# A change to a kernel

A Trainium2 kernel in raw Bass. Each change is traced through the code before it is run; then its result is given, and at the end why.

## The inputs

From the reference program:

~~~python
kernel_name = 'mk_conv_preact_d1_conv_nhwc256_90a124'
_drawn_inputs = setup_inputs
def setup_inputs(seed: int = 0):
    np.random.seed(seed)
    _w = jnp.asarray
    def _rec_inputs():
        import jax
        import jax.numpy as jnp
        _gk = jax.random.key(seed)
        x = -0.0003929 + 0.9999 * jax.random.normal(jax.random.fold_in(_gk, 1), (16, 64, 64, 256), jnp.float32)
        return x
    x = _rec_inputs()
    def _L0_conv_setup():
        import jax, jax.numpy as jnp
        import numpy as np
        B, H, W, C = (16, 64, 64, 256)
        key = jax.random.key(seed)
        k1, k2, k3 = jax.random.split(key, 3)
        x = jax.random.normal(k1, (B, H, W, C), dtype=jnp.float32)
        W_qkv = jax.random.normal(k2, (C, 3 * C), dtype=jnp.float32) / np.sqrt(C)
        W_out = jax.random.normal(k3, (C, C), dtype=jnp.float32) / np.sqrt(C)
        b_out = jnp.zeros((C,), dtype=jnp.float32)
        return {'x': x, 'W_qkv': W_qkv, 'W_out': W_out, 'b_out': b_out}
    _L0_conv_all = _L0_conv_setup()
    _L0_conv_in = {k: v for k, v in _L0_conv_all.items() if k in ('W_qkv', 'W_out', 'b_out', )}
    del _L0_conv_all
    return {
        "x": x,
        "L0_conv_W_qkv": _L0_conv_in["W_qkv"],
        "L0_conv_W_out": _L0_conv_in["W_out"],
        "L0_conv_b_out": _L0_conv_in["b_out"],
    }
def setup_inputs(seed=0):
    import zlib
    import numpy as np
    out = dict(_drawn_inputs(seed))
    spreads = {'L0_conv_b_out': (0.0, 0.1)}
    factors = {}
    for name, (base, spread) in spreads.items():
        noise = np.random.default_rng([zlib.crc32(name.encode()), seed]).standard_normal(out[name].shape)
        drawn = base * np.exp(spread * noise) if base else spread * noise
        out[name] = jnp.asarray(drawn.astype(out[name].dtype))
    for name, factor in factors.items():
        out[name] = (out[name] * factor).astype(out[name].dtype)
    return out
~~~

## The kernel

This version passes the check below. Parts that the changes do not touch are left out, as marked.

~~~python
from contextlib import ExitStack
import concourse.bass as bass
from concourse import mybir
ALU = mybir.AluOpType
ACT = mybir.ActivationFunctionType
AX_X = mybir.AxisListType.X
F32 = mybir.dt.float32
F32R = mybir.dt.float32r
P = 128
GROUPS = 32
EPS = 1e-5
TILES = 4
CH = TILES * P
NCH = 8
HALF = NCH // 2
# ... lines 16 to 18 left out
E_SLOTS = 4
S_SLOTS = 4
O_SLOTS = 4
def build(nc: bass.Bass, xt: bass.AP, xn: bass.AP, w: bass.AP, b_out: bass.AP, out: bass.AP):
    B, _, _, CB, _ = xt.shape
    C = CB * P
# ... lines 25 to 30 left out
    with ExitStack() as ctx:
        def sb(name, shape, dt=F32):
            return ctx.enter_context(nc.sbuf_tensor(name, shape, dt))
        def psum(name, shape):
            return ctx.enter_context(nc.psum_tensor(name, shape, F32))
        def sem(name):
            return ctx.enter_context(nc.semaphore(name))
        XT = NCH + len(DOUBLED)
        xt_hi = sb("xt_hi", [P, XT, CB, CH], F32R)
        with nc.sbuf_tensor("xt_raw", [P, XT, CB, CH], F32) as xt_raw:
            pass
        xt_lo = sb("xt_lo", [P, XT, CB, CH], F32R)
        with nc.sbuf_tensor("e_raw", [P, NCH, TILES, C], F32) as e_raw:
            pass
        e_lo = sb("e_lo", [P, NCH, TILES, C], F32R)
        e_hi = sb("e_hi", [P, E_SLOTS, TILES, C], F32R)
        x_hi = sb("x_hi", [P, X_SLOTS, TILES, C + 2], F32R)
        with nc.sbuf_tensor("x_raw", [P, X_SLOTS, TILES, C], F32) as x_raw:
            pass
        x_lo = sb("x_lo", [P, X_SLOTS, TILES, C], F32R)
        xs = sb("xs", [P, S_SLOTS, CH])
        with nc.sbuf_tensor("w_setup", [P, 2, CB, C], F32) as w_setup:
            pass
        o_stage = sb("o_stage", [P, O_SLOTS, CH])
        wv_t, wo = w_setup[:, 0], w_setup[:, 1]
        wk = sb("wk", [P, CB, C])
        wk_hi = sb("wk_hi", [P, CB, C], F32R)
        wk_lo = sb("wk_lo", [P, CB, C], F32R)
        wq_t = sb("wq_t", [P, CB, C])
        wq_r = sb("wq_r", [P, CB, C])
        wvo = sb("wvo", [P, CB, C])
        wvo_r = sb("wvo_r", [P, CB, C])
        wq_sum = sb("wq_sum", [P, C])
        b_col = sb("b_col", [P, CB])
        ones = sb("ones", [P, P])
        zero_eye = sb("zero_eye", [P, 3 * P])
        ident = zero_eye[:, P:2 * P]
# ... lines 68 to 75 stand in the diff
        m_hi = sb("m_hi", [P, CB, C], F32R)
        m_lo = sb("m_lo", [P, CB, C], F32R)
        bn = sb("bn", [P, CB, NCH, 6])
        mv = sb("mv", [P, CB, 2])
        dev = sb("dev", [P, CB])
        var2 = sb("var2", [P, CB])
        var_eps = sb("var_eps", [P, CB])
        neg_mean = sb("neg_mean", [P, 2, CB])
        rstd = sb("rstd", [P, 2, CB])
        m_blk = sb("m_blk", [P, 2, CB])
        wait_holder = sb("wait_holder", [P, 1])
        m_all = sb("m_all", [P, CB])
        dm = sb("dm", [P, 2, CB])
        alpha = sb("alpha", [P, 2, CB])
        z0 = sb("z0", [P, CB])
        z = sb("z", [P, CB])
        rz = sb("rz", [P, CB])
        b_mean = sb("b_mean", [P, CB])
        bias = sb("bias", [P, CB])
        ps_k = psum("ps_k", [P, 2, 2, 2 * C])
# ... lines 96 to 101 stand in the diff
        xs_loaded = [sem(f"xs_loaded{s}") for s in range(S_SLOTS)]
        stored = [sem(f"stored{s}") for s in range(O_SLOTS)]
        filled = sem("filled")
        consts_ready = sem("consts_ready")
        setup_ps = sem("setup_ps")
        setup_sb = sem("setup_sb")
        bn_done = sem("bn_done")
        mv_ready = sem("mv_ready")
        mean_ps = sem("mean_ps")
        mean_read = sem("mean_read")
        var2_ready = sem("var2_ready")
        var_ps = sem("var_ps")
        var_eps_ready = sem("var_eps_ready")
        rstd_ready = sem("rstd_ready")
        wk_hi_ready = sem("wk_hi_ready")
        wk_ready = sem("wk_ready")
        wvo_r_ready = sem("wvo_r_ready")
        xt_hi_ready = sem("xt_hi_ready")
        xt_lo_ready = sem("xt_lo_ready")
        x_hi_ready = sem("x_hi_ready")
        x_lo_ready = sem("x_lo_ready")
# ... lines 123 to 133 stand in the diff
        alpha_ready = sem("alpha_ready")
        sub_done = sem("sub_done")
        e_ready = sem("e_ready")
        e_hi_ready = sem("e_hi_ready")
        e_lo_ready = sem("e_lo_ready")
        g_ps = sem("g_ps")
        acc0_ready = sem("acc0_ready")
        z0_ready = sem("z0_ready")
        z_ready = sem("z_ready")
        rz_ready = sem("rz_ready")
        wq_r_ready = sem("wq_r_ready")
# ... lines 145 to 168 left out
        def _(sp):
            def row(ap, n):
                return ap[bass.ds(n, 1)].rearrange("a p n -> (a p) n")
            def load_xt(b, parity, j):
                sp.dma_start(xt_raw[:, slot(j, parity)].rearrange("p c n -> p (c n)"),
                             row(xt_chunks, b * NCH + j)).then_inc(xt_loaded[j], 16)
            def load_x(b, j):
                sp.dma_start(x_raw[:, j % X_SLOTS].rearrange("p t c -> p (t c)"),
                             row(xn_chunks, b * NCH + j)).then_inc(x_loaded[j % X_SLOTS], 16)
            def load_xs(b, q):
                src = xt_halves[bass.ds(b * NCH + q // CB, 1)][:, :, q % CB, :].rearrange("a p n -> (a p) n")
                sp.dma_start(xs[:, q % S_SLOTS, :], src).then_inc(xs_loaded[q % S_SLOTS], 16)
            def store(b, u, h):
                sp.wait_ge(o_ready, b * (CB * NCH) + CB * u + h + 1)
                q = CB * u + h
                sp.dma_start(row(out_halves, b * (NCH * CB) + EMIT_ORDER[u] * CB + h),
# ... lines 185 to 192 stand in the diff
            for j in DOUBLED:
                sp.wait_ge(bn_done, CB * (j + 1))
                sp.wait_ge(xt_hi_ready, j + 1)
                load_xt(1, 1, j)
            for q in range(S_SLOTS):
                load_xs(1, q)
            for q in range(S_SLOTS, CB * NCH):
                sp.wait_ge(bn_done, NCH * CB + q - S_SLOTS + 1)
                load_xs(1, q)
            def period(b, parity, more, more2):
                for j in range(X_SLOTS, NCH):
                    sp.wait_ge(g_ps, b * NCH + (j - X_SLOTS + 1))
                    load_x(b, j)
                if more2:
                    for q in range(S_SLOTS):
                        sp.wait_ge(bn_done, b * (NCH * CB) + 2 * NCH * CB - S_SLOTS + q + 1)
                        load_xs(b + 2, q)
                if more:
                    for j in range(X_SLOTS):
                        sp.wait_ge(g_ps, b * NCH + (j + NCH - X_SLOTS + 1))
                        load_x(b + 1, j)
                for u, j in enumerate(EMIT_ORDER):
                    if more2 or (more and j not in DOUBLED):
                        sp.wait_ge(e_ps, b * (CB * NCH) + CB * u + CB)
# ... lines 217 to 222 left out
                    if more2 and u < 6:
                        for q in range(S_SLOTS + 2 * u, S_SLOTS + 2 * u + 2):
                            sp.wait_ge(bn_done, b * (NCH * CB) + 2 * NCH * CB + q - S_SLOTS + 1)
                            load_xs(b + 2, q)
            images(sp, period)
            for s in stored:
                sp.wait_ge(s, 16 * B * NCH * CB // O_SLOTS)
        @block.gpsimd
        def _(pool):
            nc.gpsimd.memset(ones[:], 1.0).then_inc(consts_ready, 1)
            nc.gpsimd.memset(neg_half[:], -0.5).then_inc(consts_ready, 1)
            nc.gpsimd.memset(x_hi[:].bitcast(F32)[:, :, :, C:C + 2], 1.0).then_inc(consts_ready, 1)
            nc.gpsimd.memset(zero_eye[:], 0.0).then_inc(filled, 1)
            pool.wait_ge(filled, 1)
            nc.gpsimd.affine_select(out=ident, in_=ident, compare_op=ALU.not_equal, fill=1.0, base=0,
                                    pattern=[[-1, P]], channel_multiplier=1).then_inc(consts_ready, 1)
# ... lines 239 to 244 left out
            nc.gpsimd.affine_select(out=g3, in_=g3, compare_op=ALU.is_ge, fill=0.0, base=GC - 1,
                                    pattern=[[GC, P // GC], [0, GC]], channel_multiplier=-1).then_inc(consts_ready, 1)
# ... lines 247 to 250 left out
                s = slot(j, parity)
                nc.gpsimd.tensor_tensor(xt_lo[:, s], xt_raw[:, s], xt_hi[:, s].bitcast(F32),
                                        ALU.subtract).then_inc(xt_lo_ready, 1)
            def x_low(b, j):
                pool.wait_ge(x_hi_ready, b * NCH + (j + 1))
                s = j % X_SLOTS
                nc.gpsimd.tensor_tensor(x_lo[:, s], x_raw[:, s], x_hi[:, s, :, 0:C].bitcast(F32),
                                        ALU.subtract).then_inc(x_lo_ready, 1)
            def rstd_of(b, parity):
                pool.wait_ge(var_eps_ready, b + 1)
                nc.gpsimd.tensor_tensor(rstd[:, parity], var_eps[:], neg_half[:], ALU.pow).then_inc(rstd_ready, 1)
# ... lines 262 to 267 stand in the diff
                x_low(0, j)
            def period(b, parity, more, more2):
                if more:
                    for j in DOUBLED:
                        xt_low(b + 1, 1 - parity, j)
                x_low(b, 4)
                if more:
                    rstd_of(b + 1, 1 - parity)
                for j in range(5, NCH):
                    x_low(b, j)
                if more:
# ... lines 279 to 285 left out
        def _(pe):
            def k_mm(parity, j, t, ws, xs_, c, start, stop):
                return nc.tensor.matmul(ps_k[:, j % 2, t // 2, (t % 2) * C:(t % 2 + 1) * C],
# ... lines 289 to 291 left out
            def keys_high(b, parity, j, t0, t1):
                if t0 == 0:
                    pe.wait_ge(xt_hi_ready, b * NCH + (j + 1))
                    if j == 0:
                        pe.wait_ge(wk_ready, b + 1)
                    if j >= 2:
                        pe.wait_ge(max_done, b * (2 * NCH) + (2 * j - 2))
# ... lines 299 to 304 left out
                for t in range(t0, t1):
                    for c in range(CB):
                        last = k_mm(parity, j, t, 0, 1, c, False, c == CB - 1)
                    if t % 2 == 1:
                        last.then_inc(k_ps, 1)
            def keys(b, parity, j):
                keys_high(b, parity, j, 0, TILES)
                keys_low(b, parity, j, 0, TILES)
            def keys_tiles(b, parity, j, t0, t1):
                for t in range(t0, t1):
                    keys_high(b, parity, j, t, t + 1)
# ... lines 316 to 330 stand in the diff
                pe.wait_ge(mv_ready, b + 1)
                nc.tensor.matmul(ps_k[:, 1, 0, 0:CB], grp[:], mv[:, :, 0], start=True, stop=True).then_inc(mean_ps, 1)
            def stats_var(b):
                pe.wait_ge(var2_ready, b + 1)
                nc.tensor.matmul(ps_k[:, 1, 1, 0:CB], grp[:], var2[:], start=True, stop=True).then_inc(var_ps, 1)
            def gather_high(b, j):
                pe.wait_ge(e_hi_ready, b * NCH + (j + 1))
                if j == 0:
                    pe.wait_ge(sub_done, b * NCH + HALF)
                if j == HALF and not (isinstance(b, int) and b == 0):
                    pe.wait_ge(o_ready, b * (CB * NCH))
                pe.wait_ge(x_lo_ready, b * NCH + (j + 1))
                for t in range(TILES):
                    for d in range(CB):
                        w_ = e_hi[:, j % E_SLOTS, t, d * P:(d + 1) * P]
                        nc.tensor.matmul(ps_g[j // HALF][:, d, 0:C + 2], w_, x_hi[:, j % X_SLOTS, t, :],
                                         start=(j % HALF == 0 and t == 0), stop=False, skip_group_check=True)
                        nc.tensor.matmul(ps_g[j // HALF][:, d, 0:C], w_, x_lo[:, j % X_SLOTS, t, :],
                                         start=False, stop=False, skip_group_check=True)
            def gather_low(b, j):
                pe.wait_ge(e_lo_ready, b * NCH + (j + 1))
                for t in range(TILES):
                    for d in range(CB):
                        last = nc.tensor.matmul(ps_g[j // HALF][:, d, 0:C + 2], e_lo[:, j, t, d * P:(d + 1) * P],
                                                x_hi[:, j % X_SLOTS, t, :], start=False,
                                                stop=(j % HALF == HALF - 1 and t == TILES - 1),
                                                skip_group_check=True)
                last.then_inc(g_ps, 1)
            def gather(b, j):
                gather_high(b, j)
                gather_low(b, j)
            def combine_u(b):
                pe.wait_ge(wq_r_ready, b * CB + CB)
                for c in range(CB):
                    for d in range(CB):
                        if c == 0:
                            pe.wait_ge(acc_ready, b * CB + (d + 1))
                        last = nc.tensor.matmul(ps_g0[:, c, 0:C], acc[:, d, c * P:(c + 1) * P], wq_r[:, d, :],
                                                start=(d == 0), stop=(d == CB - 1))
                    last.then_inc(u_ps, 1)
            def combine_m(b):
                pe.wait_ge(wvo_r_ready, b + 1)
                pe.wait_ge(u_ready, b + 1)
                for i in range(CB):
                    for c in range(CB):
                        last = nc.tensor.matmul(ps_g0[:, i, 0:C], u_sb[:, c, i * P:(i + 1) * P], wvo_r[:, c, :],
                                                start=(c == 0), stop=(c == CB - 1))
                    last.then_inc(m_ps, 1)
            def bias_sum(b, parity):
                pe.wait_ge(m_full_ready, b + 1)
                for h in range(CB):
                    for c in range(CB):
                        last = nc.tensor.matmul(ps_g0[:, 0, h:h + 1], m_full[:, c, h * P:(h + 1) * P],
# ... lines 384 to 386 left out
            def emit_high(b, parity, u, h):
                if u > 0:
                    pe.wait_ge(o_ready, b * (CB * NCH) + (CB * (u - 1) + h + 1))
                elif h == 0:
                    pe.wait_ge(m_hi_ready, b + 1)
                s = slot(EMIT_ORDER[u], parity)
                for n, x_ in enumerate((xt_hi, xt_lo)):
                    for c in range(CB):
                        nc.tensor.matmul(ps_e[:, h, :], m_hi[:, c, h * P:(h + 1) * P], x_[:, s, c, :],
                                         start=(n == 0 and c == 0), stop=False, skip_group_check=True)
            def emit_low(b, parity, u, h):
                if u == 0 and h == 0:
                    pe.wait_ge(m_lo_ready, b + 1)
                s = slot(EMIT_ORDER[u], parity)
                for c in range(CB):
                    last = nc.tensor.matmul(ps_e[:, h, :], m_lo[:, c, h * P:(h + 1) * P], xt_hi[:, s, c, :],
                                            start=False, stop=(c == CB - 1), skip_group_check=True)
                last.then_inc(e_ps, 1)
            def emit(b, parity, u):
                for h in range(CB):
# ... lines 407 to 413 stand in the diff
                                            start=(e == 0), stop=(e == CB - 1))
            last.then_inc(setup_ps, 1)
# ... lines 416 to 424 stand in the diff
                    turn_max(0, 0)
                elif j == 5:
                    spread_max(0, 0)
            def period(b, parity, more, more2):
# ... lines 429 to 445 stand in the diff
                    keys_tiles(n, np_, 0, 0, 4)
                combine_u(b)
                if more:
                    keys_tiles(n, np_, 1, 0, 2)
# ... lines 450 to 460 stand in the diff
                    if more:
                        if u == 5:
                            keys_high(n, np_, 4, 0, TILES)
                            turn_max(n, 0)
                            keys_low(n, np_, 4, 0, TILES)
                            spread_max(n, 0)
                        else:
                            keys(n, np_, u - 1)
                    emit(b, parity, u)
                if more:
                    keys(n, np_, 7)
            images(pe, period)
        @block.scalar
        def _(act):
            def xt_high(b, parity, j):
                act.wait_ge(xt_loaded[j], b * 16 + 16)
                s = slot(j, parity)
                nc.scalar.activation(xt_hi[:, s], xt_raw[:, s], ACT.Copy).then_inc(xt_hi_ready, 1)
            def x_high(b, j):
                act.wait_ge(x_loaded[j % X_SLOTS], b * 32 + 16 * (j // X_SLOTS) + 16)
                s = j % X_SLOTS
                nc.scalar.activation(x_hi[:, s, :, 0:C], x_raw[:, s], ACT.Copy).then_inc(x_hi_ready, 1)
            def keys_out(b, j, h):
                act.wait_ge(k_ps, b * (2 * NCH) + (2 * j + h + 1))
                nc.scalar.activation(e_raw[:, j, 2 * h:2 * h + 2, :].rearrange("p t c -> p (t c)"),
# ... lines 486 to 497 stand in the diff
            def wvo_scaled(b, parity):
                act.wait_ge(rstd_ready, b + 1)
                for c in range(CB):
                    last = nc.scalar.activation(wvo_r[:, c, :], wvo[:, c, :], ACT.Copy,
                                                scale=rstd[:, parity, c:c + 1])
                last.then_inc(wvo_r_ready, 1)
            def wk_high(b, parity):
                act.wait_ge(rstd_ready, b + 1)
                for c in range(CB):
                    last = nc.scalar.activation(wk_hi[:, c, :], wk[:, c, :], ACT.Copy, scale=rstd[:, parity, c:c + 1])
                last.then_inc(wk_hi_ready, 1)
            def wq_scaled(b):
                act.wait_ge(rz_ready, b + 1)
                for d in range(CB):
                    nc.scalar.activation(wq_r[:, d, :], wq_t[:, d, :], ACT.Copy,
                                         scale=rz[:, d:d + 1]).then_inc(wq_r_ready, 1)
            def emit(b, u):
                for h in range(CB):
                    act.wait_ge(e_ps, b * (CB * NCH) + (CB * u + h + 1))
                    if u == 0 and h == 0:
                        act.wait_ge(bias_ready, b + 1)
                    q = CB * u + h
                    if not (isinstance(b, int) and b == 0 and q < O_SLOTS):
                        act.wait_ge(stored[q % O_SLOTS], b * (16 * NCH * CB // O_SLOTS) + 16 * (q // O_SLOTS))
                    nc.scalar.activation(o_stage[:, q % O_SLOTS, :], ps_e[:, h, :], ACT.Identity,
# ... lines 523 to 549 stand in the diff
                keys_out(b, 7, 1)
                if more:
# ... lines 552 to 564 stand in the diff
                    x_high(n, 0)
                    keys_out(n, 0, 1)
                    x_high(n, 1)
                    keys_out(n, 1, 0)
                    x_high(n, 2)
                    keys_out(n, 1, 1)
                    x_high(n, 3)
                emit(b, 0)
                emit(b, 1)
                if more:
                    xt_high(n, np_, 2)
                emit(b, 2)
                if more:
                    xt_high(n, np_, 3)
                    keys_out(n, 2, 0)
                    keys_out(n, 2, 1)
                    xt_high(n, np_, 4)
                emit(b, 3)
                if more:
                    keys_out(n, 3, 0)
                    keys_out(n, 3, 1)
                    xt_high(n, np_, 5)
                emit(b, 4)
                if more:
                    keys_out(n, 4, 0)
# ... lines 590 to 611 stand in the diff
        def _(dve):
            def bn_first(j):
                dve.wait_ge(xt_loaded[j], 16)
                for c in range(CB):
                    nc.vector.bn_stats(bn[:, c, j, :], xt_raw[:, j, c, :]).then_inc(bn_done, 1)
            def bn_half(b, q):
                dve.wait_ge(xs_loaded[q % S_SLOTS], b * (16 * NCH * CB // S_SLOTS) - 16 * NCH * CB // S_SLOTS
                            + 16 * (q // S_SLOTS) + 16)
                if q == 0:
                    dve.wait_ge(mv_ready, b)
                nc.vector.bn_stats(bn[:, q % CB, q // CB, :], xs[:, q % S_SLOTS, :]).then_inc(bn_done, 1)
            def bn_sum(b):
                dve.wait_ge(bn_done, b * (NCH * CB) + NCH * CB)
                nc.vector.memset(wait_holder[:], 0.0)
                for c in range(CB):
                    last = nc.vector.bn_aggr(mv[:, c, :], bn[:, c, :, :].rearrange("p k s -> p (k s)"))
                last.then_inc(mv_ready, 1)
            def mean_of(b, parity):
                dve.wait_ge(mean_ps, b + 1)
                nc.vector.tensor_tensor(dev[:], mv[:, :, 0], ps_k[:, 1, 0, 0:CB], ALU.subtract)
                nc.vector.tensor_scalar(neg_mean[:, parity, :], ps_k[:, 1, 0, 0:CB], -1.0, None,
                                        ALU.mult).then_inc(mean_read, 1)
                dve.wait_ge(mean_read, b + 1)
                for c in range(CB):
                    last = nc.vector.tensor_scalar(var2[:, c:c + 1], dev[:, c:c + 1], dev[:, c:c + 1], mv[:, c, 1:2],
                                                   ALU.mult, ALU.add)
                last.then_inc(var2_ready, 1)
            def var_of(b):
                dve.wait_ge(var_ps, b + 1)
                nc.vector.tensor_scalar(var_eps[:], ps_k[:, 1, 1, 0:CB], EPS, None, ALU.add).then_inc(var_eps_ready, 1)
            def wk_low(b, parity):
                dve.wait_ge(wk_hi_ready, b + 1)
                for c in range(CB):
                    last = nc.vector.scalar_tensor_tensor(out=wk_lo[:, c, :], in0=wk[:, c, :],
                                                          scalar=rstd[:, parity, c:c + 1],
                                                          in1=wk_hi[:, c, :].bitcast(F32),
                                                          op0=ALU.mult, op1=ALU.subtract)
# ... lines 649 to 680 stand in the diff
                for d in range(CB):
                    last = nc.vector.tensor_scalar(dm[:, :, d], m_blk[:, :, d], m_all[:, d:d + 1], None, ALU.subtract)
                last.then_inc(dm_ready, 1)
            def shift(b, j):
                blk = j // HALF
                src = (ps_g0, ps_k[:, 0])[blk]
                if j % HALF == 0:
                    dve.wait_ge(bc_ps, b * 2 + (blk + 1))
                nc.vector.tensor_tensor(e_raw[:, j], e_raw[:, j],
# ... lines 690 to 696 stand in the diff
                dve.wait_ge(g_ps, b * NCH + HALF)
                dve.wait_ge(alpha_ready, b + 1)
                nc.vector.tensor_tensor(z0[:], ps_g0[:, :, C], alpha[:, 0, :], ALU.mult).then_inc(z0_ready, 1)
                for d in range(CB):
                    last = nc.vector.tensor_scalar(acc[:, d, :], ps_g0[:, d, 0:C], alpha[:, 0, d:d + 1], None, ALU.mult)
                last.then_inc(acc0_ready, 1)
            def take_second(b):
                dve.wait_ge(g_ps, b * NCH + NCH)
                dve.wait_ge(z0_ready, b + 1)
                for d in range(CB):
                    last = nc.vector.scalar_tensor_tensor(out=z[:, d:d + 1], in0=ps_e[:, d, C:C + 1],
                                                          scalar=alpha[:, 1, d:d + 1], in1=z0[:, d:d + 1],
                                                          op0=ALU.mult, op1=ALU.add)
# ... lines 710 to 713 left out
                for d in range(CB):
                    nc.vector.scalar_tensor_tensor(out=acc[:, d, :], in0=ps_e[:, d, 0:C], scalar=alpha[:, 1, d:d + 1],
                                                   in1=acc[:, d, :], op0=ALU.mult, op1=ALU.add).then_inc(acc_ready, 1)
# ... lines 717 to 721 left out
            def take_u(b, parity):
                for c in range(CB):
                    dve.wait_ge(u_ps, b * CB + (c + 1))
                    last = nc.vector.scalar_tensor_tensor(out=u_sb[:, c, :], in0=wq_sum[:],
                                                          scalar=neg_mean[:, parity, c:c + 1], in1=ps_g0[:, c, 0:C],
                                                          op0=ALU.mult, op1=ALU.add)
                last.then_inc(u_ready, 1)
            def take_m(b, parity):
                for i in range(CB):
                    dve.wait_ge(m_ps, b * CB + (i + 1))
                    last = nc.vector.scalar_tensor_tensor(out=m_hi[:, i, :], in0=ps_g0[:, i, 0:C],
                                                          scalar=rstd[:, parity, i:i + 1], in1=eye[i],
                                                          op0=ALU.mult, op1=ALU.add)
                last.then_inc(m_hi_ready, 1)
                for i in range(CB):
                    last = nc.vector.scalar_tensor_tensor(out=m_full[:, i, :], in0=ps_g0[:, i, 0:C],
                                                          scalar=rstd[:, parity, i:i + 1], in1=eye[i],
                                                          op0=ALU.mult, op1=ALU.add)
# ... lines 740 to 743 left out
            def bias_of(b):
                dve.wait_ge(bias_ps, b + 1)
                dve.wait_ge(b_mean_ready, b + 1)
                if not (isinstance(b, int) and b == 0):
                    dve.wait_ge(o_ready, b * (CB * NCH))
                nc.vector.tensor_tensor(bias[:], ps_g0[:, 0, 0:CB], b_mean[:], ALU.add).then_inc(bias_ready, 1)
            for j in range(NCH):
                bn_first(j)
            bn_sum(0)
            mean_of(0, 0)
            var_of(0)
            wk_low(0, 0)
            for j in range(HALF):
# ... lines 757 to 772 stand in the diff
            e_low(0, 0)
            shift(0, 2)
            key_maxes(0, 6)
# ... lines 776 to 805 stand in the diff
                take_u(b, parity)
                if more:
# ... lines 808 to 846 stand in the diff
    import concourse.bacc as bacc
    from concourse.bass_utils import run_bass_kernel_spmd
    x = np.asarray(inputs["x"])
    B, H, W, C = x.shape
    CB = C // P
    xt = np.ascontiguousarray(x.reshape(B, NCH, CH, CB, P).transpose(0, 1, 4, 3, 2))
    xn = np.ascontiguousarray(x.reshape(B, NCH, TILES, P, C).transpose(0, 1, 3, 2, 4))
    w_qkv, w_out = np.asarray(inputs["L0_conv_W_qkv"]), np.asarray(inputs["L0_conv_W_out"])
    parts = (w_qkv[:, C:2 * C], w_qkv[:, 0:C].T, w_qkv[:, 2 * C:3 * C].T, w_out)
    w = np.ascontiguousarray(np.stack([a.reshape(CB, P, C).transpose(1, 0, 2) for a in parts], axis=1))
# ... lines 857 to 867 left out
~~~

## The check

Each version is built for the chip and then run in the instruction-level simulator with its race detector on. The run must end, and the outputs must be finite and agree with the reference within bounds. A version can fail by a data race, a semaphore race, a deadlock, NaN or inf, wrong values, a read of memory that it has not written, or a refusal by the build. The simulator fills memory that was never written with NaN and refuses most reads of bytes that still belong to an earlier tile. The race detector takes semaphore waits and drains, with what follows from them, as order. Queue order serves between TensorE's matmuls and transposes, except in the row-tile case below; on another engine it does not order a compute instruction's write after an earlier compute instruction's read, whatever the distance. It also counts as data races, when nothing orders them, two engines on one PSUM bank and 32-partition quadrant, reads included; two matmuls from different row tiles of one tiling mode into one bank and quadrant; and two Pool instructions in which different Q7 cores both read or both write the same 16 partitions, the cores being counted from each operand's start partition. A wait on an engine's compute instruction covers its earlier compute instructions. Most reads of SBUF or PSUM bytes last written under another tensor's name are refused, padding included.

## Change 1, to the kernel above

~~~diff
--- before.py
+++ after.py
@@ -68,8 +68,7 @@
         eye = [zero_eye[:, P:3 * P], zero_eye[:, 0:2 * P]]
         grp = sb("grp", [P, P])
         neg_half = sb("neg_half", [P, CB])
-        mx = sb("mx", [P, TILES * C])
-        diag = sb("diag", [P, CB, P])
+        mx = sb("mx", [P, 2 * C])
         acc = sb("acc", [P, CB, C])
         u_sb = sb("u_sb", [P, CB, C])
         m_full = acc
@@ -96,6 +95,7 @@
         ps_g0 = psum("ps_g0", [P, CB, CH])
         ps_e = psum("ps_e", [P, CB, CH])
         ps_g = (ps_g0, ps_e)
+        wk_loaded = sem("wk_loaded")
         w_loaded = sem("w_loaded")
         xt_loaded = [sem(f"xt_loaded{j}") for j in range(NCH)]
         x_loaded = [sem(f"x_loaded{s}") for s in range(X_SLOTS)]
@@ -123,11 +123,8 @@
         k_ps = sem("k_ps")
         k_out = sem("k_out")
         max_done = sem("max_done")
-        fold_a = sem("fold_a")
-        fold_done = sem("fold_done")
         t_ps = sem("t_ps")
         m_blk_ready = sem("m_blk_ready")
-        diag_ready = sem("diag_ready")
         bc_ps = sem("bc_ps")
         m_all_ready = sem("m_all_ready")
         dm_ready = sem("dm_ready")
@@ -185,8 +182,9 @@
                              o_stage[:, q % O_SLOTS, :]).then_inc(stored[q % O_SLOTS], 16)
             for j in range(NCH):
                 load_xt(0, 0, j)
-            for i, to in enumerate((wk, wq_t, wv_t, wo)):
-                sp.dma_start(to[:] if i < 2 else to, w[:, i]).then_inc(w_loaded, 16)
+            sp.dma_start(wk[:], w[:, 0]).then_inc(wk_loaded, 16)
+            for i, to in enumerate((wq_t[:], wv_t, wo)):
+                sp.dma_start(to, w[:, i + 1]).then_inc(w_loaded, 16)
             sp.dma_start(b_col[:], b_out).then_inc(w_loaded, 16)
             for j in range(X_SLOTS):
                 load_x(0, j)
@@ -262,6 +260,7 @@
             for j in range(5):
                 xt_low(0, 0, j, first=True)
             rstd_of(0, 0)
+            pool.wait_ge(wk_ready, 1)
             for j in range(5, NCH):
                 xt_low(0, 0, j, first=True)
             for j in range(X_SLOTS):
@@ -316,15 +315,18 @@
                     keys_low(b, parity, j, t, t + 1)
             def turn_max(b, blk):
                 to = (ps_g0, ps_k[:, 0])[blk]
-                pe.wait_ge(fold_done, b * 2 + (blk + 1))
+                pe.wait_ge(max_done, b * (2 * NCH) + (NCH * blk + NCH))
                 for d in range(CB):
-                    last = nc.tensor.transpose(to[:, 0, d * P:(d + 1) * P], mx[:, d * P:(d + 1) * P], ident)
+                    for h in range(2):
+                        last = nc.tensor.transpose(to[:, 0, (2 * d + h) * P:(2 * d + h + 1) * P],
+                                                   mx[:, h * C + d * P:h * C + (d + 1) * P], ident)
                 last.then_inc(t_ps, 1)
             def spread_max(b, blk):
                 to = (ps_g0, ps_k[:, 0])[blk]
-                pe.wait_ge(diag_ready, b * 2 + (blk + 1))
+                pe.wait_ge(m_blk_ready, b * 2 + (blk + 1))
                 for d in range(CB):
-                    last = nc.tensor.matmul(to[:, 1, d * P:(d + 1) * P], ones[:], diag[:, d, :],
+                    last = nc.tensor.matmul(to[:, 1, d * P:(d + 1) * P],
+                                            m_blk[:, blk, d:d + 1].broadcast_to([P, P]), ident,
                                             start=(d == 0), stop=True, skip_group_check=True)
                 last.then_inc(bc_ps, 1)
             def stats_mean(b):
@@ -407,7 +409,11 @@
                     emit_high(b, parity, u, h)
                     emit_low(b, parity, u, h)
             pe.wait_ge(consts_ready, 5)
-            pe.wait_ge(w_loaded, 80)
+            stats_mean(0)
+            stats_var(0)
+            keys(0, 0, 0)
+            keys(0, 0, 1)
+            pe.wait_ge(w_loaded, 64)
             for c in range(CB):
                 for e in range(CB):
                     last = nc.tensor.matmul(ps_g0[:, c, 0:C], wv_t[:, e, c * P:(c + 1) * P], wo[:, e, :],
@@ -416,9 +422,7 @@
             for d in range(CB):
                 last = nc.tensor.matmul(ps_e[:, 0, 0:C], ones[:], wq_t[:, d, :], start=(d == 0), stop=(d == CB - 1))
             last.then_inc(setup_ps, 1)
-            stats_mean(0)
-            stats_var(0)
-            for j in range(NCH):
+            for j in range(2, NCH):
                 keys(0, 0, j)
                 if j == 4:
                     pe.wait_ge(setup_sb, 2)
@@ -429,17 +433,13 @@
                 gather(b, 0)
                 gather_high(b, 1)
                 turn_max(b, 1)
+                if more:
+                    stats_mean(b + 1)
                 gather_low(b, 1)
                 spread_max(b, 1)
-                gather_high(b, 2)
-                if more:
-                    stats_mean(b + 1)
-                gather_low(b, 2)
-                gather_high(b, 3)
                 if more:
                     stats_var(b + 1)
-                gather_low(b, 3)
-                for j in range(HALF, NCH):
+                for j in range(2, NCH):
                     gather(b, j)
                 n, np_ = b + 1, 1 - parity
                 if more:
@@ -450,11 +450,11 @@
                 combine_m(b)
                 if more:
                     keys_tiles(n, np_, 1, 2, 4)
-                for h in range(CB):
-                    emit_high(b, parity, 0, h)
+                emit_high(b, parity, 0, 0)
                 bias_sum(b, parity)
-                for h in range(CB):
-                    emit_low(b, parity, 0, h)
+                emit_low(b, parity, 0, 0)
+                emit_high(b, parity, 0, 1)
+                emit_low(b, parity, 0, 1)
                 emit(b, parity, 1)
                 emit(b, parity, 2)
                 for u in range(3, NCH):
@@ -486,12 +486,10 @@
                                      ps_k[:, j % 2, h, :], ACT.Copy).then_inc(k_out, 1)
             def exps(b, j):
                 act.wait_ge(sub_done, b * NCH + (j + 1))
-                nc.scalar.activation(e_raw[:, j], e_raw[:, j], ACT.Exp).then_inc(e_ready, 1)
-            def e_high(b, j):
-                act.wait_ge(e_ready, b * NCH + (j + 1))
                 if j >= E_SLOTS:
                     act.wait_ge(g_ps, b * NCH + (j - E_SLOTS + 1))
-                nc.scalar.activation(e_hi[:, j % E_SLOTS], e_raw[:, j], ACT.Copy).then_inc(e_hi_ready, 1)
+                nc.scalar.activation(e_hi[:, j % E_SLOTS], e_raw[:, j], ACT.Exp).then_inc(e_hi_ready, 1)
+                nc.scalar.activation(e_raw[:, j], e_raw[:, j], ACT.Exp).then_inc(e_ready, 1)
             def scales(b):
                 act.wait_ge(dm_ready, b + 1)
                 nc.scalar.activation(alpha[:], dm[:], ACT.Exp).then_inc(alpha_ready, 1)
@@ -523,27 +521,27 @@
                                          bias=bias[:, h:h + 1]).then_inc(o_ready, 1)
             for j in range(NCH):
                 xt_high(0, 0, j)
-            act.wait_ge(setup_ps, 1)
-            nc.scalar.activation(wvo[:], ps_g0[:, :, 0:C], ACT.Copy).then_inc(setup_sb, 1)
-            act.wait_ge(setup_ps, 2)
-            nc.scalar.activation(wq_sum[:], ps_e[:, 0, 0:C], ACT.Copy).then_inc(setup_sb, 1)
+            act.wait_ge(wk_loaded, 16)
             wk_high(0, 0)
             act.wait_ge(consts_ready, 5)
             for j in range(X_SLOTS):
                 x_high(0, j)
                 keys_out(0, j, 0)
                 keys_out(0, j, 1)
+                if j == 1:
+                    act.wait_ge(setup_ps, 1)
+                    nc.scalar.activation(wvo[:], ps_g0[:, :, 0:C], ACT.Copy).then_inc(setup_sb, 1)
+                    act.wait_ge(setup_ps, 2)
+                    nc.scalar.activation(wq_sum[:], ps_e[:, 0, 0:C], ACT.Copy).then_inc(setup_sb, 1)
             act.wait_ge(setup_sb, 2)
             for j in range(4, NCH):
                 if j >= 6:
                     exps(0, 2 * j - 12)
-                    e_high(0, 2 * j - 12)
                 if j < 7:
                     keys_out(0, j, 0)
                     keys_out(0, j, 1)
                 if j >= 6:
                     exps(0, 2 * j - 11)
-                    e_high(0, 2 * j - 11)
             def period(b, parity, more, more2):
                 n, np_ = b + 1, 1 - parity
                 keys_out(b, 7, 0)
@@ -552,13 +550,13 @@
                     for j in DOUBLED:
                         xt_high(n, np_, j)
                 wvo_scaled(b, parity)
-                scales(b)
                 for j in range(HALF, NCH):
                     x_high(b, j)
+                    if j == HALF:
+                        scales(b)
                     exps(b, j)
-                    e_high(b, j)
-                    if j == 5 and more:
-                        wk_high(n, np_)
+                if more:
+                    wk_high(n, np_)
                 wq_scaled(b)
                 if more:
                     keys_out(n, 0, 0)
@@ -590,22 +588,18 @@
                     keys_out(n, 4, 1)
                     xt_high(n, np_, 6)
                     exps(n, 0)
-                    e_high(n, 0)
                 emit(b, 5)
                 if more:
                     exps(n, 1)
-                    e_high(n, 1)
                     keys_out(n, 5, 0)
                     keys_out(n, 5, 1)
                     xt_high(n, np_, 7)
                 emit(b, 6)
                 if more:
                     exps(n, 2)
-                    e_high(n, 2)
                     keys_out(n, 6, 0)
                     keys_out(n, 6, 1)
                     exps(n, 3)
-                    e_high(n, 3)
                 emit(b, 7)
             images(act, period)
         @block.vector
@@ -649,32 +643,23 @@
                 last.then_inc(wk_ready, 1)
             def key_max(b, j, h):
                 dve.wait_ge(k_out, b * (2 * NCH) + (2 * j + h + 1))
-                to = mx[:, h * 2 * C:(h + 1) * 2 * C]
-                if j % HALF == 0:
+                if j % HALF == 0 and h == 0:
                     if j or not (isinstance(b, int) and b == 0):
                         dve.wait_ge(t_ps, b * 2 + j // HALF)
-                    nc.vector.tensor_copy(to, ps_k[:, j % 2, h, :]).then_inc(max_done, 1)
+                    nc.vector.tensor_copy(mx[:], ps_k[:, j % 2, h, :]).then_inc(max_done, 1)
                     return
-                dve.wait_ge(max_done, b * (2 * NCH) + (2 * j - 2 + h + 1))
-                nc.vector.tensor_tensor(to, ps_k[:, j % 2, h, :], to, ALU.max).then_inc(max_done, 1)
+                dve.wait_ge(max_done, b * (2 * NCH) + (2 * j + h))
+                nc.vector.tensor_tensor(mx[:], ps_k[:, j % 2, h, :], mx[:], ALU.max).then_inc(max_done, 1)
             def key_maxes(b, j):
                 key_max(b, j, 0)
                 key_max(b, j, 1)
-            def fold(b, blk):
-                dve.wait_ge(max_done, b * (2 * NCH) + (NCH * blk + NCH))
-                nc.vector.tensor_tensor(mx[:, 0:2 * C], mx[:, 0:2 * C], mx[:, 2 * C:4 * C], ALU.max).then_inc(fold_a, 1)
-                dve.wait_ge(fold_a, b * 2 + (blk + 1))
-                nc.vector.tensor_tensor(mx[:, 0:C], mx[:, 0:C], mx[:, C:2 * C], ALU.max).then_inc(fold_done, 1)
             def block_max(b, blk):
                 src = (ps_g0, ps_k[:, 0])[blk]
                 dve.wait_ge(t_ps, b * 2 + (blk + 1))
-                nc.vector.tensor_reduce(m_blk[:, blk, :], src[:, 0, 0:C].rearrange("p (d n) -> p d n", d=CB),
+                nc.vector.tensor_reduce(m_blk[:, blk, :], src[:, 0, :].rearrange("p (d n) -> p d n", d=CB),
                                         AX_X, ALU.max).then_inc(m_blk_ready, 1)
-                dve.wait_ge(m_blk_ready, b * 2 + (blk + 1))
-                for d in range(CB):
-                    last = nc.vector.tensor_scalar(diag[:, d, :], ident, m_blk[:, blk, d:d + 1], None, ALU.mult)
-                last.then_inc(diag_ready, 1)
             def block_scales(b):
+                dve.wait_ge(m_blk_ready, b * 2 + 2)
                 nc.vector.tensor_reduce(m_all[:], m_blk[:].rearrange("p k d -> p d k"), AX_X,
                                         ALU.max).then_inc(m_all_ready, 1)
                 dve.wait_ge(m_all_ready, b + 1)
@@ -690,7 +675,7 @@
                                         src[:, 1, 0:C].unsqueeze(1).broadcast_to([P, TILES, C]),
                                         ALU.subtract).then_inc(sub_done, 1)
             def e_low(b, j):
-                dve.wait_ge(e_hi_ready, b * NCH + (j + 1))
+                dve.wait_ge(e_ready, b * NCH + (j + 1))
                 nc.vector.tensor_tensor(e_lo[:, j], e_raw[:, j], e_hi[:, j % E_SLOTS].bitcast(F32),
                                         ALU.subtract).then_inc(e_lo_ready, 1)
             def take_first(b):
@@ -757,16 +742,14 @@
                 key_maxes(0, j)
                 for q in range(2 * j, 2 * j + 2):
                     bn_half(1, q)
-            fold(0, 0)
             for q in range(8, 12):
                 bn_half(1, q)
+            block_max(0, 0)
             key_maxes(0, 4)
-            dve.wait_ge(consts_ready, 5)
-            block_max(0, 0)
             for q in range(12, 14):
                 bn_half(1, q)
+            shift(0, 0)
             key_maxes(0, 5)
-            shift(0, 0)
             shift(0, 1)
             for q in range(14, 16):
                 bn_half(1, q)
@@ -776,30 +759,32 @@
             shift(0, 3)
             for j in range(1, HALF):
                 e_low(0, j)
+            bn_sum(1)
             def period(b, parity, more, more2):
                 n, np_ = b + 1, 1 - parity
+                def bn_halves(q0, q1):
+                    if more2:
+                        for q in range(q0, q1):
+                            bn_half(b + 2, q)
                 key_maxes(b, 7)
-                fold(b, 1)
-                if more:
-                    bn_sum(n)
                 block_max(b, 1)
+                if more:
+                    mean_of(n, np_)
                 block_scales(b)
                 mean_bias(b, parity)
                 shift(b, 4)
                 if more:
-                    mean_of(n, np_)
+                    var_of(n)
                 shift(b, 5)
                 e_low(b, 4)
-                if more:
-                    var_of(n)
                 take_first(b)
                 shift(b, 6)
                 e_low(b, 5)
                 shift(b, 7)
-                if more:
-                    wk_low(n, np_)
                 e_low(b, 6)
                 e_low(b, 7)
+                if more:
+                    wk_low(n, np_)
                 take_second(b)
                 if more:
                     key_max(n, 0, 0)
@@ -808,39 +793,31 @@
                     key_max(n, 0, 1)
                 take_m(b, parity)
                 bias_of(b)
-                if more:
-                    key_maxes(n, 1)
+                if not more:
+                    return
+                key_maxes(n, 1)
+                bn_halves(0, 4)
+                key_maxes(n, 2)
+                bn_halves(4, 8)
+                key_maxes(n, 3)
+                block_max(n, 0)
+                bn_halves(8, 10)
+                shift(n, 0)
+                key_maxes(n, 4)
+                bn_halves(10, 12)
+                shift(n, 1)
+                e_low(n, 0)
+                shift(n, 2)
+                key_maxes(n, 5)
+                bn_halves(12, 14)
+                e_low(n, 1)
+                shift(n, 3)
+                e_low(n, 2)
+                key_maxes(n, 6)
+                bn_halves(14, 16)
+                e_low(n, 3)
                 if more2:
-                    for q in range(8):
-                        bn_half(b + 2, q)
-                if more:
-                    key_maxes(n, 2)
-                if more2:
-                    for q in range(8, 12):
-                        bn_half(b + 2, q)
-                if more:
-                    key_maxes(n, 3)
-                    fold(n, 0)
-                if more2:
-                    for q in range(12, 14):
-                        bn_half(b + 2, q)
-                if more:
-                    block_max(n, 0)
-                    shift(n, 0)
-                    key_maxes(n, 4)
-                    shift(n, 1)
-                    e_low(n, 0)
-                if more2:
-                    for q in range(14, 16):
-                        bn_half(b + 2, q)
-                if more:
-                    shift(n, 2)
-                    key_maxes(n, 5)
-                    e_low(n, 1)
-                    shift(n, 3)
-                    e_low(n, 2)
-                    key_maxes(n, 6)
-                    e_low(n, 3)
+                    bn_sum(b + 2)
             images(dve, period)
 def kernel(**inputs):
     import numpy as np
~~~

### Trace

1. Hunks in order.
   - `mx` shrinks to `[P, 2*C]` and `diag` goes.
   - `wk_loaded` is added. `fold_a`, `fold_done` and `diag_ready` go.
   - SP loads `wk` on its own semaphore, and the other weights total 64 on `w_loaded`.
   - Pool gains `wait_ge(wk_ready, 1)`.
   - `turn_max` makes four transposes filling bank 0 of `to`. `spread_max` multiplies a broadcast `m_blk` column by `ident` into bank 1.
   - PE setup runs stats and keys 0 and 1 before the weight products.
   - PE period moves `stats_mean` and `stats_var` earlier and reorders emit 0.
   - ACT `exps` now writes `e_hi` and then `e_raw`. `e_high` goes.
   - ACT setup copies move to after keys_out 1. `scales` and `wk_high` move later.
   - DVE `key_max` folds both halves into one `mx`. `fold` and the diag step go. `e_low` waits on `e_ready`, and the `bn`, `mean_of`, `var_of` and `wk_low` calls move.

2. Weight loads. `wk` brings `wk_loaded` to 16. The three others plus `b_col` give 4*16 = 64, and PE waits `w_loaded` 64, the full sum, so no partial count can pass. ACT waits `wk_loaded` 16 before `wk_high(0, 0)`. DVE's `wk_low` reads `wk` after `wk_hi_ready`, which follows from that wait.

3. Does the startup order deadlock? PE's `stats_mean(0)` needs `mv_ready` 1, which comes from `bn_first` and `bn_sum(0)`. `var_eps_ready` leads to Pool `rstd_of(0, 0)`, placed before the new Pool wait. ACT `wk_high` follows, then DVE `wk_low`, which raises `wk_ready`. PE `keys(0,0,0)` and `keys(0,0,1)` need only that and the xt halves they read. If those include `xt_lo`, chunks 0 to 4 precede the Pool wait. PE then does the weight products without needing ACT, so ACT's `setup_ps` waits at j == 1 are met. PE at j = 4 waits `setup_sb` 2, which ACT has raised by then. The chain runs forward.

4. Could keys 1 overwrite the statistics in `ps_k[:, 1]` too early? `wk_ready` comes after `var_of(0)` and `mean_of(0, 0)` on DVE, and a wait on an instruction covers its earlier ones. The banks are free.

5. `key_max`, first trips. At j=0, h=0 it copies into `mx` and raises `max_done` to 1. At j=0, h=1 it waits 2*0+1 = 1. At j=1, h=0 it waits 2. At j=3, h=1 it waits 7 and leaves 8. `turn_max(0, 0)` waits NCH = 8. At j=4, h=0 it waits `t_ps` 1, so PE has read `mx`. At j=7 the total is 16, as the block-1 `turn_max` needs. The in-place maxima are each ordered by their own wait.

6. Transposes: d in 0..1 and h in 0..1 fill columns 0..511, one bank. `block_max` reduces `src[:, 0, :]`, 512 columns viewed as d=2 by n=256, so each d gets its two 128-column halves. In `spread_max`, lhsT[k,m] = m_blk[k] and rhs is the identity, giving out[m,n] = m_blk[n], the intended row in every partition. The first product with `start` clears bank 1's bits, and the second writes fresh columns. The operands are SBUF fp32. `m_blk` is written before `m_blk_ready`, which PE waits for.

7. Moved statistics. After `turn_max(b, 1)` has waited for all sixteen maxima, `ps_k[:, 1]` has no reader left, since each maximum waited `k_out`. DVE runs `mean_of(n)` right after `block_max(b, 1)`. `stats_var` comes after `spread_max`, whose wait `m_blk_ready` is raised earlier on DVE. There is no cycle. `bn_sum(1)` rewrites `mv` after its `bn_done` wait, which covers the earlier DVE reads, and the PE read is covered by `mean_ps`.

8. Now `exps`, for b=0, j=0. ACT waits `sub_done` 1, then issues:
   `activation(e_hi[:, j % E_SLOTS], e_raw[:, j], ACT.Exp).then_inc(e_hi_ready, 1)`
   `activation(e_raw[:, j], e_raw[:, j], ACT.Exp).then_inc(e_ready, 1)`.
   The first reads `e_raw[:, 0]`, 4*256 fp32 per partition. The second writes those same bytes. Does a wait stand between them? The only ACT waits in the function, on `sub_done` and on `g_ps` for j >= 4, both come before the first activation. Nothing between the two waits `e_hi_ready`.

9. Could order come another way? The detector takes waits and drains, with what follows from them. Queue order serves between TensorE's matmuls and transposes, except in the row-tile case, and on another engine it does not order a compute instruction's write after an earlier compute instruction's read. ScalarE's FIFO issue is therefore not enough. Another engine's wait on `e_hi_ready`, such as PE's in `gather_high`, would have to come back to ACT before the second activation, and none can, since nothing lies between. The old code read `e_raw` in `e_high` only after `wait_ge(e_ready, ...)`, and its in-place Exp had no earlier unfenced reader of the exponent input. The removed wait `e_ready` went with `e_high`. Every trip, j=0, j=4 and j=7, has the same unordered pair.

10. `e_low` waits `e_ready` j+1, which is the second activation and covers the first, so both `e_raw` and `e_hi` are complete there. For j=4, `e_hi` slot 0 is reused after `g_ps` 1, and `gather_low(0)` is later in PE order than its e_hi reads. The values would be sound: e_hi is the rounded Exp, and e_raw the full one.

11. `scales` after `x_high(b, 4)`: that needs x slot data loaded after `g_ps` 1, which PE reaches through `gather(b, 0)` without `alpha`. DVE's `take_first` waits `alpha_ready` only after `shift` 4 and 5 and `e_low(4)`. `e_low(4)` needs `exps(4)`, reached after `scales`, and `dm_ready` was raised earlier. `wk_high(n)` follows `exps(7)`, and DVE `wk_low(n)` follows `e_low(7)`, so it is reachable.

12. Emit 0: `bias_sum` writes `ps_g0` bank 0 while `ps_e` bank 0 holds the open group, in different banks. `emit_high` on `ps_e` bank 1 comes after DVE's `take_second`, ordered through `acc_ready`. This holds.

13. The start-up, the max path and the schedules hold as far as printed. The fault that remains is the write of `e_raw[:, j]` by the second Exp after the unfenced read by the first, present on every schedule from j=0 of the first image. Values would likely be right, so the race report is the expected first failure.

Verdict before the run: it fails with a data race (chance of passing: 6 in 100).

### Result

The version passed the check. It also gave the right result on a Trainium2 chip.

## Why change 1 passed

A near version failed with a data race:

~~~text
RaceCondition: Single-core race (core 0)
READ(wk) without proper synchronization with prior op WRITE(wk) that updates wk_loaded to 16, but this READ only waited on wk_loaded >= 0. The prior op is SDMA packets on HWDGE queue of SP (qSPDynamicHW) engines 0,1,2,3,4,5,6,7,8,9,10,11,12,13,14,15 (#8 on engine 0).
Prior Instruction I-60 :  SP DMACopy out=[dt.float32@wk_set:[[512, 128], [1, 512]]] in=[dt.float32@in_w_dram_set:[[2048, 128], [1, 512]]] queue=qSPDynamicHW mode=Copy oob_is_err=True cce_op=AluOpType.bypass single_packet=False ant_dge_precooked=True  update:S[wk_loaded]+=16
[cut]
~~~

From that version to this one:

~~~diff
--- before.py
+++ after.py
@@ -522,4 +522,5 @@
             for j in range(NCH):
                 xt_high(0, 0, j)
+            act.wait_ge(wk_loaded, 16)
             wk_high(0, 0)
             act.wait_ge(consts_ready, 5)
~~~

The easiest break is the start-up order. `wk_high(0, 0)` used to follow `act.wait_ge(setup_ps, 1)` and `act.wait_ge(setup_ps, 2)`. PE raised those only after `pe.wait_ge(w_loaded, 80)`, a total that included the `wk` load. The change puts `wk` on `wk_loaded`, moves the two `setup_ps` waits after keys_out of chunk 1, and so takes that cover away. `act.wait_ge(wk_loaded, 16)` replaces it. One DMA adds 16, and the Trainium skill's DMA page says only the full 16 means all data has landed.

The near version lacks exactly this line. Its message names the DMA write of `wk`, "updates wk_loaded to 16", and a READ that waited only for 0. The earlier `xt_loaded` waits cannot stand in, since they are for the xt loads, which SP issues before the `wk` load. DVE's `wk_low` is covered through `wk_hi_ready`.

The two Exp activations on `e_raw[:, j]` also pass. Both read the same bytes, and the second writes in place exactly what it reads. Likely its own read, behind the first one's on the in-order ScalarE queue, is why this is no race. No message shows it. Their values are consistent: `e_low` waits `e_ready`, raised by the second.

The trace in hindsight. Steps 9 and 13 went wrong. Step 8 is true in what it states: no wait stands between the two. It paired `activation(e_hi[:, j % E_SLOTS], e_raw[:, j], ACT.Exp)` with the following `activation(e_raw[:, j], e_raw[:, j], ACT.Exp)`, and step 9 applied the write-after-read rule of the check literally. It assumed without checking that an in-place write counts like a write by an instruction that never read those bytes. The printed code shows the difference: the second activation has `e_raw[:, j]` as input and output under one access pattern, so each element is read by the first, then by the second, then written. The check's wording alone does not grant this exemption; only the pass shows that no race was reported, and the reason stays likely. Step 13 then treated the finding as present on every schedule.

Step 2 did name the wait that matters, `wk_loaded` 16, and closed it correctly, but did not say that the moved `setup_ps` waits had protected `wk` before.

To carry over. When a load gets its own semaphore and its first reader moves ahead of older waits, find a wait for the full 16 before that reader. Before calling a race on a ScalarE write after an earlier read, note whether the writer itself reads the same elements in place, as the second Exp here does.
